# A change to a kernel

A Trainium2 kernel in raw Bass. Each change is traced through the code before it is run; then its result is given, and at the end why.

## The inputs

From the reference program:

~~~python
kernel_name = 'mk_dlrm_tower_d1_rec_r8_5b49fd'
~~~

The reference program's inputs, by name, type and shape:

~~~text
dense_ctx: float32 [512, 16]
ids: int32 [512, 32]
tbl_0: float32 [12500, 64]
tbl_1: float32 [125000, 64]
tbl_2: float32 [1000, 64]
tbl_3: float32 [12500, 64]
tbl_4: float32 [125000, 64]
tbl_5: float32 [1250, 64]
tbl_6: float32 [12500, 64]
tbl_7: float32 [1250, 64]
tbl_8: float32 [12500, 64]
tbl_9: float32 [125000, 64]
tbl_10: float32 [1250, 64]
tbl_11: float32 [1000, 64]
tbl_12: float32 [1000, 64]
tbl_13: float32 [1000, 64]
tbl_14: float32 [12500, 64]
tbl_15: float32 [1000, 64]
tbl_16: float32 [1250, 64]
tbl_17: float32 [1250, 64]
tbl_18: float32 [12500, 64]
tbl_19: float32 [1250, 64]
tbl_20: float32 [12500, 64]
tbl_21: float32 [1000, 64]
tbl_22: float32 [1250, 64]
tbl_23: float32 [1250, 64]
tbl_24: float32 [12500, 64]
tbl_25: float32 [1000, 64]
tbl_26: float32 [1000, 64]
tbl_27: float32 [1000, 64]
tbl_28: float32 [1250, 64]
tbl_29: float32 [1000, 64]
tbl_30: float32 [1000, 64]
tbl_31: float32 [1000, 64]
W_top1: float32 [272, 512]
b_top1: float32 [512]
W_top2: float32 [512, 256]
b_top2: float32 [256]
W_top3: float32 [256, 1]
L0_rec_W0: float32 [128, 1024]
L0_rec_b0: float32 [128]
L0_rec_W1: float32 [128, 2048]
L0_rec_b1: float32 [128]
L0_rec_W2: float32 [128, 2048]
L0_rec_b2: float32 [128]
~~~

## The kernel

This version passes the check below. Parts that the changes do not touch are left out, as marked.

~~~python
from contextlib import ExitStack
import concourse.bass as bass
from concourse import mybir
FP32 = mybir.dt.float32
INT32 = mybir.dt.int32
ALU = mybir.AluOpType
ACT = mybir.ActivationFunctionType
B, NF, K = 512, 32, 64
C = 64
P = 128
DENSE = 16
BANK = 512
GROUPS = B // P
TILES = 8
SMP = 2 * TILES
STEPS = B // SMP
IN_GROUP = P // SMP
QUARTERS = 4
FQ = NF // QUARTERS
PAIRS_OF_STEPS = STEPS // 2
LOOKUP_PAIRS = PAIRS_OF_STEPS - QUARTERS
PF = NF // 2
E8 = PF // 2
WIDE, TOP, LOW, CROSS = E8 * NF, E8 * PF, E8 * E8, E8 * PF
ONE, X_ALL = 0, 1
WIDE_A = X_ALL + NF
LOW_A = WIDE_A + WIDE
CR = LOW_A + LOW
TOP_B = CR + CROSS
LOW_B = TOP_B + TOP
X_A2 = LOW_B + LOW
COLS = X_A2 + PF
PAIRCOLS = X_A2 - WIDE_A
TW = PF + WIDE + LOW
A_FROM, B_FROM = X_ALL + PF, CR
BLOCKS = ((WIDE_A, 0, E8, 0, NF), (LOW_A, E8, E8, E8, E8), (CR, E8, E8, PF, PF),
          (TOP_B, PF, E8, PF, PF), (LOW_B, PF + E8, E8, PF + E8, E8))
NCH = PAIRCOLS // P
LOT = 4
LOTS = 2 * NCH
LOTS_AFTER = {0: 0, 1: 1, 3: 2, 4: 3, 6: 4}
H_AFTER = {2: (0,), 4: (1,), 5: (2,), 7: (3, 4)}
H1_ORDER = (2, 3, 0, 1)
SLOTS = 4
NS = 1 + NF
G1COLS, G0COLS = PF * SMP, NS * SMP // 4
KEEP = G1COLS + G0COLS
EARLY_GROUPS = GROUPS - 1
EARLY = EARLY_GROUPS * NF * C // KEEP
def dlrm_tower(nc, dense_ctx, ids, tables, W_top1, b_top1, W_top2, b_top2, W_top3,
               W0, b0, W1, b1, W2, b2, y_out):
    ctx = ExitStack()
    with ctx:
        def sb(name, shape, dt=FP32):
            return ctx.enter_context(nc.sbuf_tensor(name, shape, dt))
        def ps(name, shape):
            return ctx.enter_context(nc.psum_tensor(name, shape, FP32))
        def sem(name):
            return ctx.enter_context(nc.semaphore(name))
        XCOLS, PCOLS = GROUPS * NF * C, TILES * COLS
        xp = sb("xp", [P, XCOLS + 2 * PCOLS])
        X_rows = xp[:, 0:XCOLS].rearrange("p (u s) -> p u s", s=C)
        PX = [xp[:, XCOLS + e * PCOLS:XCOLS + (e + 1) * PCOLS].rearrange("p (t c) -> p t c", t=TILES)
              for e in range(2)]
        T_flat = sb("T_sb", [P, SMP * PF * NF])
        T_sb = T_flat[:, :].rearrange("p (h t z y) -> p h t z y", h=2, t=TILES, z=PF)
        PT = sb("PT", [P, SLOTS, BANK])
        E_q = sb("E_q", [P, FQ, K])
        H_sb = sb("H_sb", [P, BANK])
        H_T = sb("H_T", [P, TILES, C])
# ... lines 71 to 74 left out
        V_T = sb("V_T", [P, 4, P])
        b1_all = sb("b1_all", [P, C])
        W0T = sb("W0T", [P, NCH, C])
# ... lines 78 to 80 left out
        ident = sb("ident", [P, P])
# ... lines 82 to 97 left out
        W0_sym = T_flat[0:C, 7168:7168 + PAIRCOLS]
# ... lines 99 to 110 left out
        kept_out = nc.dram_tensor("kept_out", [STEPS, P, KEEP], FP32, kind="Internal").ap()
        psT = ps("psT", [P, 4, BANK])
        psP = ps("psP", [P, 2, BANK])
        psH = ps("psH", [P, BANK])
# ... lines 115 to 117 left out
        w0_in, w1_in, w2_in = sem("w0_in"), sem("w1_in"), sem("w2_in")
# ... lines 119 to 122 left out
        w0_sym = sem("w0_sym")
        zb_ready = sem("zb_ready")
        w_tr = sem("w_tr")
        w_evac = sem("w_evac")
        first_rows = [sem(f"first_rows{q}") for q in range(QUARTERS)]
        rows_in = sem("rows_in")
        lookups_begun = sem("lookups_begun")
        x_tr = sem("x_tr")
        x_evac = sem("x_evac")
        blocks_0 = sem("blocks_0")
        px_ready = sem("px_ready")
        px_used = sem("px_used")
        p_tr = sem("p_tr")
        lot_evac = [sem(f"lot_evac{k}") for k in range(2)]
        p_used = sem("p_used")
        h_evac = sem("h_evac")
        h_tr = sem("h_tr")
        ht_ready = sem("ht_ready")
        t_ready = sem("t_ready")
        a_evac = sem("a_evac")
        b_evac = sem("b_evac")
        mirrored = sem("mirrored")
        g1_kept = sem("g1_kept")
        g0_evac = sem("g0_evac")
        kept_sent = sem("kept_sent")
        kept_free = sem("kept_free")
        turns = sem("turns")
        g2_ready = sem("g2_ready")
        g2_evac = sem("g2_evac")
# ... lines 152 to 154 left out
        h1_ready, h1_evac = sem("h1_ready"), sem("h1_evac")
        h2_ready, h2_evac = sem("h2_ready"), sem("h2_evac")
        y_ready, y_evac, y_sent = sem("y_ready"), sem("y_evac"), sem("y_sent")
        W_BANKS = 4 + 4 + 4 + 3
        SMALL = 13
        block = ctx.enter_context(nc.Block())
        @block.sync
        def _(sp):
            sp.dma_start(ids_0[:, :], ids[0:P, :]).then_inc(ids0_in, 16)
            sp.dma_start(W1_raw.rearrange("p i z -> p (i z)"), W1).then_inc(w1_in, 16)
            sp.dma_start(W0_raw.rearrange("p i z -> p (i z)"), W0).then_inc(w0_in, 16)
            sp.dma_start(W2_raw.rearrange("p i z -> p (i z)"), W2).then_inc(w2_in, 16)
            sp.dma_start(d_raw, dense_ctx.rearrange("(g p) d -> p g d", p=P)).then_inc(w2_in, 16)
            sp.dma_start(b1_all[:, :], b1[0:C].unsqueeze(0).broadcast_to([P, C])).then_inc(b1_in, 16)
            for r in (slice(0, C), slice(C, P)):
                sp.dma_start(b0_col[r, :], b0[0:C].unsqueeze(1)).then_inc(small_in, 16)
                sp.dma_start(zb[r, 0:1], b0[C:P].unsqueeze(1)).then_inc(small_in, 16)
                sp.dma_start(zb[r, 1:2], b1[C:P].unsqueeze(1)).then_inc(small_in, 16)
            sp.dma_start(zb[:, 2:3], b2.unsqueeze(1)).then_inc(small_in, 16)
            sp.dma_start(Wt1[:, :, :], W_top1[0:2 * P, :].rearrange("(a p) n -> p a n", p=P)).then_inc(small_in, 16)
            sp.dma_start(Wt1d[:, :], W_top1[2 * P:2 * P + DENSE, :]).then_inc(small_in, 16)
            sp.dma_start(Wt2[:, :, :], W_top2.rearrange("(a p) n -> p a n", p=P)).then_inc(small_in, 16)
            sp.dma_start(Wt3[:, :], W_top3.rearrange("(a p) o -> p (a o)", p=P),
                         allow_slow_non_contiguous=True).then_inc(small_in, 16)
            sp.dma_start(bt1[:, :], b_top1.rearrange("(m p) -> p m", p=P),
                         allow_slow_non_contiguous=True).then_inc(small_in, 16)
            sp.dma_start(bt2[:, :], b_top2.rearrange("(m p) -> p m", p=P),
                         allow_slow_non_contiguous=True).then_inc(small_in, 16)
            sp.sem_inc(kept_free, 2)
            def send(n, e):
                sp.wait_ge(g1_kept, n + 1)
                sp.dma_start(kept_out[bass.ds(n, 1), :, :].rearrange("a p c -> (a p) c"), kept[:, e, :])\
                  .then_inc(kept_sent, 16)
                sp.wait_ge(kept_sent, 16 * (n + 1))
                sp.sem_inc(kept_free, 1)
            def fetch(n0, n1):
                sp.dma_start(G01[:, n0:n1, :], kept_out[n0:n1].rearrange("n p c -> p n c")).then_inc(g01_in, 16)
            early_pairs = EARLY_GROUPS * QUARTERS
            with sp.Fori(0, early_pairs) as r:
                for e in range(2):
                    send(2 * r + e, e)
            sp.wait_ge(px_ready, 2 * early_pairs)
            fetch(0, EARLY)
            with sp.Fori(early_pairs, PAIRS_OF_STEPS - 1) as r:
                for e in range(2):
                    send(2 * r + e, e)
            send(STEPS - 2, 0)
            sp.wait_ge(px_ready, STEPS)
            sp.wait_ge(px_used, STEPS - 1)
            fetch(EARLY, STEPS - 1)
            send(STEPS - 1, 1)
            fetch(STEPS - 1, STEPS)
            sp.wait_ge(y_evac, 1)
            sp.dma_start(y_out.rearrange("b o -> o b"), y_sb).then_inc(y_sent, 16)
            sp.wait_ge(y_sent, 16)
        @block.gpsimd
        def _(pool):
            nc.gpsimd.memset(ident[:, :], 0.0).then_inc(identity, 1)
            pool.wait_ge(identity, 1)
            nc.gpsimd.affine_select(out=ident[:, :], in_=ident[:, :], compare_op=ALU.not_equal, fill=1.0,
                                    base=0, pattern=[[-1, P]], channel_multiplier=1).then_inc(identity, 1)
            pool.wait_ge(ids0_in, 16)
            for z in range(NF):
                nc.gpsimd.indirect_dma_start(
                    out=E_0[:, z, :], out_offset=None, in_=tables[z],
                    in_offset=bass.IndirectOffsetOnAxis(ap=ids_0[:, z:z + 1], axis=0),
                ).then_inc(first_rows[z // FQ], 16)
            def lookups(g, q):
                pool.wait_ge(x_tr, QUARTERS * g + q)
                pool.sem_inc(lookups_begun, 1)
                if q == 0:
                    pool.dma_start(ids_g[:, :], ids[bass.ds(g * P, P), :]).then_inc(idsg_in, 16)
                    pool.wait_ge(idsg_in, 16 * g)
                    pool.sem_inc(lookups_begun, 1)
                for z in range(FQ * q, FQ * q + FQ):
                    nc.gpsimd.indirect_dma_start(
                        out=E_q[:, z - FQ * q, :], out_offset=None, in_=tables[z],
                        in_offset=bass.IndirectOffsetOnAxis(ap=ids_g[:, z:z + 1], axis=0),
                    ).then_inc(rows_in, 16)
            with pool.Fori(1, GROUPS) as g:
                for q in range(QUARTERS):
                    lookups(g, q)
        @block.tensor
        def _(pe):
            mm = nc.tensor.matmul
            def transposed_to(out, rows, first, eye):
                n = rows.shape[1]
                return mm(out[first:first + n], rows, eye, start=True, stop=True, tile_position=(0, first))
            def x_transposes(rows, bank):
                for a in range(FQ):
                    for h in range(2):
                        last = transposed_to(psP[:, bank, C * a:C * a + C], rows[:, a, :], C * h,
                                             ident[:, C * h:C * h + C])
                last.then_inc(x_tr, 1)
            def lot_transposes(m, e, c, lot):
                if c:
                    pe.wait_ge(lot_evac[lot], NCH * m + c)
                c0 = WIDE_A + P * c
                for a in range(LOT):
                    last = nc.tensor.transpose(psP[:, lot, P * a:P * a + P],
                                               PX[e][:, lot * LOT + a, c0:c0 + P], ident[:, :])
                last.then_inc(p_tr, 1)
            def h_matmuls(m, e, c):
                k = 2 * c
                for lot in range(2):
                    pe.wait_ge(lot_evac[lot], NCH * m + c + 1)
                for lot in range(2):
                    last = mm(psH[C * lot:C * lot + C, :], W0T[:, c, :],
                              PT[:, (LOTS * e + k + lot) % SLOTS, :],
                              start=(c == 0), stop=(c == NCH - 1), tile_position=(0, C * lot))
                last.then_inc(p_used, 1)
            def h_transposes(m):
                pe.wait_ge(h_evac, m + 1)
                for a in range(LOT):
                    last = nc.tensor.transpose(psT[:, 0, P * a:P * a + P], H_sb[:, P * a:P * a + P],
                                               ident[:, :])
                last.then_inc(h_tr, 1)
            count = [0]
            def next_bank():
                k = count[0]
                count[0] += 1
                if k >= 4:
                    pe.wait_ge(w_evac, k - 3)
                return psT[:, k % 4, :]
            pe.wait_ge(identity, 2)
            pe.wait_ge(w1_in, 16)
            def rows_to_xt(q):
                pe.wait_ge(first_rows[q], 16 * FQ)
                if q >= 2:
                    pe.wait_ge(x_evac, q - 1)
                x_transposes(E_0[:, FQ * q:FQ * q + FQ, :], q % 2)
# ... lines 286 to 296 left out
            for y in range(0, NF, 8):
                bank = next_bank()
                for a in range(8):
                    for j in range(4):
                        last = transposed_to(bank[:, C * a:C * a + C], W0_raw[:, :, y + a], NF * j, ident[:, C:P])
                last.then_inc(w_tr, 1)
            rows_to_xt(1)
            pe.wait_ge(w2_in, 32)
            for y in range(0, PF, 4):
                bank = next_bank()
                for a in range(4):
                    for part in range(2):
                        last = transposed_to(bank[:, P * a:P * a + P], W2_raw[:, 0:C, PF * part + y + a],
                                             C * part, ident[:, :])
                last.then_inc(w_tr, 1)
            bank = next_bank()
            for g in range(GROUPS):
                last = nc.tensor.transpose(bank[0:DENSE, P * g:P * g + P], d_raw[:, g, :], ident[:, :])
            last.then_inc(w_tr, 1)
            pe.wait_ge(w0_sym, 1)
            bank = next_bank()
            for c in range(NCH):
                last = nc.tensor.transpose(bank[:, C * c:C * c + C], W0_sym[:, P * c:P * c + P], ident[0:C, 0:C])
            last.then_inc(w_tr, 1)
            rows_to_xt(2)
            pe.wait_ge(v_raw, 1)
            bank = next_bank()
            for j in range(4):
                last = transposed_to(bank[:, 0:P], V_raw, NF * j, ident[:, :])
            last.then_inc(w_tr, 1)
            rows_to_xt(3)
            pe.wait_ge(w_evac, W_BANKS)
            for c in range(NCH):
                pe.wait_ge(blocks_0, (1, 1, 2, 3, 4)[c])
                for lot in range(2):
                    lot_transposes(0, 0, c, lot)
                if c:
                    h_matmuls(0, 0, c - 1)
            h_matmuls(0, 0, NCH - 1)
            h_transposes(0)
            pe.wait_ge(px_ready, 1)
            pe.wait_ge(small_in, 16 * SMALL)
            pe.sem_inc(g2_ready, 1)
            def step(n, e, lookups, last_step):
                m, f = n + 1, 1 - e
                if lookups:
                    pe.wait_ge(rows_in, 8 * FQ * (n + 2))
                    pe.wait_ge(lot_evac[1], NCH * (n + 1))
                    x_transposes(E_q, 1)
                pe.wait_ge(ht_ready, 2 * (n + 1))
                pe.wait_ge(g0_evac, n + 1)
                for t in range(TILES):
                    if t >= 2:
                        pe.wait_ge(a_evac, TILES * n + t - 1)
                        pe.wait_ge(b_evac, TILES * n + t - 1)
                    if t != 1:
                        pe.sem_inc(turns, 1)
# ... lines 354 to 364 left out
                    if t in LOTS_AFTER:
                        if t == 0:
                            pe.wait_ge(px_ready, m + 1)
                            if lookups:
                                pe.wait_ge(x_evac, QUARTERS + n // 2 + 1)
                        for lot in range(2):
                            lot_transposes(m, f, LOTS_AFTER[t], lot)
                def g0():
                    pe.wait_ge(g2_evac, n + 1)
                    pe.wait_ge(a_evac, TILES * (n + 1))
                    pe.wait_ge(b_evac, TILES * (n + 1))
                    g2(1)
                    for t in range(TILES):
                        for h in range(2):
                            x = PX[e][C * h:C * h + C, t, ONE:ONE + NS]
                            j, q = t % 4, t // 4
                            last = mm(psT[NF * j:NF * j + NF, 2 + h, NS * q:NS * q + NS], x[:, 1:], x,
                                      start=True, stop=True, tile_position=(C * h, NF * j))
                    last.then_inc(px_used, 1)
                done = [0]
                def g2(count):
                    for z in range(done[0], min(PF, done[0] + count)):
                        if z == E8:
                            pe.wait_ge(mirrored, 2 * (n + 1))
                            pe.sem_inc(turns, 1)
                        for part in range(2):
                            last = mm(psG[C * part:C * part + C, 0:SMP * PF], W1c[:, z, :],
                                      T_sb[:, :, :, z, PF * part:PF * part + PF].rearrange("p h t y -> p (h t) y"),
                                      start=(z == 0), stop=(z == PF - 1), tile_position=(0, C * part))
                        done[0] = z + 1
                        if z == PF - 1:
                            last.then_inc(g2_ready, 1)
                g0()
                if not last_step:
                    g2(2)
                    h_transposes(m)
                g2(PF)
            def pair(r, lookups, last_pair=False):
                step(2 * r, 0, lookups, False)
                step(2 * r + 1, 1, False, last_pair)
            with pe.Fori(0, LOOKUP_PAIRS) as r:
                pair(r, True)
            with pe.Fori(LOOKUP_PAIRS, PAIRS_OF_STEPS - 1) as r:
                pair(r, False)
# ... lines 409 to 430 left out
            last.then_inc(z0_ready, 1)
            def h1_parts(m, first):
                cols = slice(P * m, P * m + P)
                if first:
                    mm(psT[:, m, :], Wt1[:, 1, cols], zB, start=True, stop=False)
                    mm(psT[:, m, :], Wt1d[:, cols], dT[:, :], start=False, stop=False)
                else:
                    mm(psT[:, m, :], Wt1[:, 0, cols], zA, start=False, stop=True).then_inc(h1_ready, 1)
            pe.wait_ge(zb_evac, 1)
            for m in (2, 3):
# ... lines 441 to 458 left out
        def _(act):
            copy = nc.scalar.copy
            k = 0
            def weights():
                act.wait_ge(w_tr, k + 1)
                return psT[:, k % 4, :]
            for z in range(0, PF, 4):
                bank = weights().rearrange("p (a o) -> p a o", a=4)
                copy(W1c[:, z:z + 4, :], bank[:, :, 0:C])
                copy(W1h[:, z:z + 4, :], bank[:, :, C:P]).then_inc(w_evac, 1)
                k += 1
            act.wait_ge(zeroed, 1)
            for y in range(0, NF, 8):
                bank = weights().rearrange("p (a o) -> p a o", a=8)
                for j in range(4):
                    r = slice(NF * j, NF * j + NF)
                    last = copy(W0z[r, y:y + 8, j % 2, :], bank[r])
                last.then_inc(w_evac, 1)
                k += 1
            for y in range(0, PF, 4):
                copy(W2c[:, y:y + 4, :], weights().rearrange("p (a o) -> p a o", a=4)).then_inc(w_evac, 1)
                k += 1
            bank = weights()
            for g in range(GROUPS):
                cols = slice(P * g, P * g + P)
                last = copy(dT[:, cols].rearrange("d (n h t) -> d h n t", h=2, t=TILES),
                            bank[0:DENSE, cols].rearrange("d (h n t) -> d h n t", h=2, t=TILES))
            last.then_inc(w_evac, 1)
            k += 1
            copy(W0T[:, :, :], weights()[:, 0:C * NCH].rearrange("p (c i) -> p c i", i=C)).then_inc(w_evac, 1)
            k += 1
            bank = weights()
            for j in range(4):
                r = slice(NF * j, NF * j + NF)
                last = copy(V_T[r, j, :], bank[r, 0:P])
            last.then_inc(w_evac, 1)
            act.wait_ge(small_in, 16 * SMALL)
            def lot_copy(m, e, c, lot):
                act.wait_ge(p_tr, LOTS * m + 2 * c + lot + 1)
                if not (isinstance(m, int) and m == 0 and c < 2):
                    act.wait_ge(p_used, NCH * m + c - 1)
                copy(PT[:, (LOTS * e + 2 * c + lot) % SLOTS, :], psP[:, lot, :]).then_inc(lot_evac[lot], 1)
            def h_copies(m):
                act.wait_ge(p_used, NCH * (m + 1))
                nc.scalar.activation(H_sb[:, :], psH[:, :], ACT.Identity, bias=b0_col[:, :])\
                    .then_inc(h_evac, 1)
                act.wait_ge(h_tr, m + 1)
                for lot in range(2):
                    copy(H_T[:, LOT * lot:LOT * lot + LOT, :],
                         psT[:, 0, :].rearrange("p (a l i) -> p a l i", l=2, i=C)[:, :, lot, :])\
                        .then_inc(ht_ready, 1)
            for c in range(NCH):
                for lot in range(2):
                    lot_copy(0, 0, c, lot)
            h_copies(0)
            act.sem_inc(g2_evac, 1)
            def step(n, e, last_step):
                act.wait_ge(g2_ready, n + 1)
                act.wait_ge(kept_free, n + 1)
                G1 = kept[:, e, 0:G1COLS].rearrange("p (z h t) -> p h t z", z=PF, h=2)
                own, other = slice(C, P), slice(0, C)
                for t in range(TILES):
                    act.wait_ge(t_ready, TILES * n + t + 1)
                    pair = psT[own, 2 * (t % 2):2 * (t % 2) + 2, :]
                    cross = pair[:, :, 0:CROSS].rearrange("p h (z y) -> p h z y", z=E8)
                    low0 = CROSS + TOP
                    copy(T_sb[other, :, t, E8:PF, PF:NF], cross)
                    copy(T_sb[own, :, t, :, E8:PF], cross.rearrange("p h z y -> p h y z"))
                    copy(T_sb[own, :, t, 0:E8, PF:NF],
                         pair[:, :, CROSS:low0].rearrange("p h (z y) -> p h z y", z=E8))
                    copy(T_sb[own, :, t, E8:PF, PF + E8:NF],
                         pair[:, :, low0:low0 + LOW].rearrange("p h (z y) -> p h z y", z=E8))
                    copy(G1[own, :, t, :], pair[:, :, TW - PF:TW]).then_inc(b_evac, 1)
                    if not last_step and t in LOTS_AFTER:
                        lot_copy(n + 1, 1 - e, LOTS_AFTER[t], 1)
                if not last_step:
                    h_copies(n + 1)
                act.wait_ge(g2_ready, n + 2)
                copy(G2_sb[:, :, bass.ds(n * SMP, SMP)],
                     psG[:, 0:SMP * PF].rearrange("p (s y) -> p y s", y=PF)).then_inc(g2_evac, 1)
            with act.Fori(0, PAIRS_OF_STEPS - 1) as r:
                for e in range(2):
                    step(2 * r + e, e, False)
            step(STEPS - 2, 0, False)
            step(STEPS - 1, 1, True)
            act.wait_ge(zb_ready, 1)
            ident_plus = ACT.Identity
            act.wait_ge(z2_ready, 1)
            nc.scalar.activation(zB, psH[:, :], ident_plus, bias=zb64[:, 2:3]).then_inc(zb_evac, 1)
            act.wait_ge(z1_ready, 1)
            for half in range(2):
                r = slice(C * half, C * half + C)
                cols = slice(B // 2 * half, B // 2 * half + B // 2)
                nc.scalar.activation(zA[C:P, cols], psP[r, 0, 0:B // 2], ident_plus,
                                     bias=zb64[r, 1:2]).then_inc(za_evac, 1)
            act.wait_ge(z0_ready, 1)
            for j in range(4):
                r = slice(C * (j % 2), C * (j % 2) + C)
                nc.scalar.activation(zA[0:C, j:B:4], psT[r, j // 2, 0:P], ident_plus,
                                     bias=zb64[r, 0:1]).then_inc(za_evac, 1)
            for k, m in enumerate(H1_ORDER):
                act.wait_ge(h1_ready, k + 1)
                nc.scalar.activation(h1[:, m, :], psT[:, m, :], ACT.Relu, bias=bt1[:, m:m + 1])\
                    .then_inc(h1_evac, 1)
            act.wait_ge(h2_ready, 1)
            for m in range(2):
                nc.scalar.activation(h2[:, m, :], psP[:, m, :], ACT.Relu, bias=bt2[:, m:m + 1])\
                    .then_inc(h2_evac, 1)
            act.wait_ge(y_ready, 1)
            for g in range(GROUPS):
                cols = slice(P * g, P * g + P)
                last = copy(y_sb[:, cols].rearrange("o (h n t) -> o h n t", h=2, t=TILES),
                            psH[0:1, cols].rearrange("o (n h t) -> o h n t", h=2, t=TILES))
            last.then_inc(y_evac, 1)
        @block.vector
        def _(dve):
            tt = nc.vector.tensor_tensor
            cp = nc.vector.tensor_copy
            nc.vector.memset(V_T[:, :, :], 0.0)
            nc.vector.memset(W0z[:, :, :, :], 0.0).then_inc(zeroed, 1)
            dve.wait_ge(w0_in, 16)
            w0 = W0_raw[0:C, :, :]
            def weights_of(col, z, nz, y, ny, folded, width):
                out = W0_sym[:, col - WIDE_A:col - WIDE_A + nz * width].rearrange("p (z y) -> p z y", z=nz)
                out = out[:, :, width - ny:width] if folded else out[:, :, 0:ny]
                a = w0[:, z:z + nz, y:y + ny]
                if folded:
                    return tt(out, a, w0[:, y:y + ny, z:z + nz].rearrange("p y z -> p z y"), ALU.add)
                return cp(out, a)
            weights_of(WIDE_A, 0, E8, 0, E8, False, NF)
            weights_of(WIDE_A, 0, E8, E8, NF - E8, True, NF)
            weights_of(LOW_A, E8, E8, E8, E8, False, E8)
            weights_of(CR, E8, E8, PF, PF, True, PF)
            weights_of(TOP_B, PF, E8, PF, E8, False, PF)
            weights_of(TOP_B, PF, E8, PF + E8, E8, True, PF)
            weights_of(LOW_B, PF + E8, E8, PF + E8, E8, False, E8).then_inc(w0_sym, 1)
            dve.wait_ge(w2_in, 32)
            dve.wait_ge(b1_in, 16)
            tt(W2_b1, W2_raw, b1_all[:, :].unsqueeze(2).broadcast_to([P, C, NF]), ALU.mult).then_inc(v_products, 1)
            dve.wait_ge(v_products, 1)
            nc.vector.tensor_reduce(V_raw, W2_b1.rearrange("p i z -> p z i"), mybir.AxisListType.X, ALU.add)\
                .then_inc(v_raw, 1)
            dve.wait_ge(small_in, 16 * SMALL)
            nc.vector.tensor_scalar_mul(zb64[:, :], zb[:, :], float(K)).then_inc(zb_ready, 1)
            def x_copy(bank, out):
                cp(out, psP[:, bank, :].rearrange("p (a s) -> p a s", a=FQ)).then_inc(x_evac, 1)
            def xt(first_row, first_tile, z, n):
                return X_rows[:, bass.ds(first_row + z, n), bass.ds(first_tile, TILES)]\
                    .rearrange("p z t -> p t z")
            def outer(e, first_row, first_tile, block, y0, ny):
                col, z, nz, y, width = block
                return tt(PX[e][:, :, col:col + nz * width]
                          .rearrange("p t (z y) -> p t z y", z=nz)[:, :, :, y0 - y:y0 - y + ny],
                          xt(first_row, first_tile, z, nz).unsqueeze(3).broadcast_to([P, TILES, nz, ny]),
                          xt(first_row, first_tile, y0, ny).unsqueeze(2).broadcast_to([P, TILES, nz, ny]),
                          ALU.mult)
            def x_of(e, first_row, first_tile):
                cp(PX[e][:, :, X_ALL:X_ALL + NF], xt(first_row, first_tile, 0, NF))
                return cp(PX[e][:, :, X_A2:COLS], xt(first_row, first_tile, 0, PF))
            def products(e, first_row, first_tile):
                for block in BLOCKS:
                    outer(e, first_row, first_tile, block, block[3], block[4])
                x_of(e, first_row, first_tile).then_inc(px_ready, 1)
            for e in range(2):
                nc.vector.memset(PX[e][:, :, ONE:ONE + 1], 1.0)
            for q in range(QUARTERS):
                dve.wait_ge(x_tr, q + 1)
                x_copy(q % 2, X_rows[:, FQ * q:FQ * q + FQ, :])
                dve.wait_ge(x_evac, q + 1)
                for block in BLOCKS:
                    if block[3] <= FQ * q < block[3] + block[4]:
                        last = outer(0, 0, 0, block, FQ * q, FQ)
                        if q == QUARTERS - 1:
                            last.then_inc(blocks_0, 1)
            x_of(0, 0, 0).then_inc(px_ready, 1)
            dve.sem_inc(g0_evac, 1)
            products(1, 0, TILES)
            def lot_copy(m, e, c):
                dve.wait_ge(p_tr, LOTS * m + 2 * c + 1)
                dve.wait_ge(p_used, NCH * m + c - 1)
                cp(PT[:, (LOTS * e + 2 * c) % SLOTS, :], psP[:, 0, :]).then_inc(lot_evac[0], 1)
            def step(n, e, last_step):
                dve.wait_ge(g2_ready, n + 1)
                dve.wait_ge(kept_free, n + 1)
                G1 = kept[:, e, 0:G1COLS].rearrange("p (z h t) -> p h t z", z=PF, h=2)
                own, other = slice(0, C), slice(C, P)
                for t in range(TILES):
                    dve.wait_ge(t_ready, TILES * n + t + 1)
                    pair = psT[own, 2 * (t % 2):2 * (t % 2) + 2, :]
                    wide = pair[:, :, PF:PF + WIDE].rearrange("p h (z y) -> p h z y", z=E8)
                    cp(T_sb[own, :, t, 0:E8, :], wide)
                    cp(T_sb[other, :, t, :, 0:E8], wide[:, :, :, PF:NF].rearrange("p h z y -> p h y z"))
                    cp(T_sb[own, :, t, E8:PF, E8:PF],
                       pair[:, :, PF + WIDE:TW].rearrange("p h (z y) -> p h z y", z=E8))
                    cp(G1[own, :, t, :], pair[:, :, 0:PF]).then_inc(a_evac, 1)
                    if not last_step and t in LOTS_AFTER:
                        lot_copy(n + 1, 1 - e, LOTS_AFTER[t])
                dve.wait_ge(a_evac, TILES * (n + 1))
                dve.wait_ge(b_evac, TILES * (n + 1))
                T = T_flat[:, :].rearrange("p (s z y) -> p s z y", s=SMP, z=PF)
                for part in range(2):
                    r = slice(C * part, C * part + C)
                    y0, y1, y2 = PF * part, PF * part + E8, PF * part + PF
                    cp(T[r, :, E8:PF, y0:y1], T[r, :, 0:E8, y1:y2].rearrange("p s z y -> p s y z"))\
                        .then_inc(mirrored, 1)
                dve.wait_ge(px_used, n + 1)
                cp(kept[:, e, G1COLS:KEEP].rearrange("p (y h q) -> p h q y", y=NS, h=2),
                   psT[:, 2:4, 0:2 * NS].rearrange("p h (q y) -> p h q y", y=NS)).then_inc(g0_evac, 1)
            def kept_done(n):
                dve.wait_ge(g0_evac, n + 2)
                dve.sem_inc(g1_kept, 1)
            def pair(r, lookups, more):
                first_row = dve.snap(((r + 1) // QUARTERS) * NF) if more else 0
                first_tile = dve.snap(((r + 1) % QUARTERS) * 2 * TILES) if more else 0
                for e in range(2):
                    if lookups and e == 0:
                        dve.wait_ge(x_tr, QUARTERS + r + 1)
                        x_copy(1, X_rows[:, bass.ds((r + QUARTERS) * FQ, FQ), :])
                    step(2 * r + e, e, e == 1 and not more)
                    if more:
                        if lookups and e == 0:
                            dve.wait_ge(x_evac, QUARTERS + r + 1)
                        products(e, first_row, first_tile + TILES * e)
                    kept_done(2 * r + e)
            with dve.Fori(0, LOOKUP_PAIRS) as r:
# ... lines 684 to 687 left out
_TABLES = [f"tbl_{f}" for f in range(NF)]
_INS = ["dense_ctx", "ids", *_TABLES, "W_top1", "b_top1", "W_top2", "b_top2", "W_top3",
        "L0_rec_W0", "L0_rec_b0", "L0_rec_W1", "L0_rec_b1", "L0_rec_W2", "L0_rec_b2"]
def kernel(**inputs):
# ... lines 692 to 697 left out
    for name in _INS:
        a = _np.ascontiguousarray(inputs[name])
        arrays[f"in_{name}"] = a
        aps[name] = nc.dram_tensor(f"in_{name}", a.shape, _mybir.dt.from_np(a.dtype), kind="ExternalInput").ap()
    y = nc.dram_tensor("y", [B, 1], _mybir.dt.float32, kind="ExternalOutput").ap()
# ... lines 703 to 709 left out
~~~

## The check

Each version is built for the chip and then run in the instruction-level simulator with its race detector on. The run must end, and the outputs must be finite and agree with the reference within bounds. A version can fail by a data race, a semaphore race, a deadlock, NaN or inf, wrong values, a read of memory that it has not written, or a refusal by the build. The simulator fills memory that was never written with NaN and refuses most reads of bytes that still belong to an earlier tile.

## Change 1, to the kernel above

~~~diff
--- before.py
+++ after.py
@@ -20,27 +20,32 @@
 PAIRS_OF_STEPS = STEPS // 2
 LOOKUP_PAIRS = PAIRS_OF_STEPS - QUARTERS
 PF = NF // 2
-E8 = PF // 2
-WIDE, TOP, LOW, CROSS = E8 * NF, E8 * PF, E8 * E8, E8 * PF
+E8, E4 = PF // 2, PF // 4
+A_BLOCKS = ((0, E4, 0, NF), (E4, E4, E4, NF - E4), (E8, E4, E8, E8), (E8 + E4, E4, E8 + E4, E4))
+CROSS_BLOCK = (E8, E8, PF, PF)
+B_BLOCKS = tuple((PF + E4 * k, E4, PF + E4 * k, PF - E4 * k) for k in range(4))
+BLOCKS = A_BLOCKS + (CROSS_BLOCK,) + B_BLOCKS
 ONE, X_ALL = 0, 1
-WIDE_A = X_ALL + NF
-LOW_A = WIDE_A + WIDE
-CR = LOW_A + LOW
-TOP_B = CR + CROSS
-LOW_B = TOP_B + TOP
-X_A2 = LOW_B + LOW
+PAIRS = X_ALL + NF
+def columns_of(blocks):
+    return sum(nz * ny for _, nz, _, ny in blocks)
+FIRST = {block: PAIRS + columns_of(BLOCKS[:k]) for k, block in enumerate(BLOCKS)}
+PAIRCOLS = columns_of(BLOCKS)
+X_A2 = PAIRS + PAIRCOLS
 COLS = X_A2 + PF
-PAIRCOLS = X_A2 - WIDE_A
-TW = PF + WIDE + LOW
-A_FROM, B_FROM = X_ALL + PF, CR
-BLOCKS = ((WIDE_A, 0, E8, 0, NF), (LOW_A, E8, E8, E8, E8), (CR, E8, E8, PF, PF),
-          (TOP_B, PF, E8, PF, PF), (LOW_B, PF + E8, E8, PF + E8, E8))
-NCH = PAIRCOLS // P
+TW = PF + columns_of(A_BLOCKS)
+A_FROM, B_FROM = X_ALL + PF, FIRST[CROSS_BLOCK]
+CHUNKS = [(P * c, min(P, PAIRCOLS - P * c)) for c in range(-(-PAIRCOLS // P))]
+NCH = len(CHUNKS)
+LACKS = ((E4, 0, E4), (E8, 0, E8), (E8 + E4, E8, E4))
 LOT = 4
 LOTS = 2 * NCH
 LOTS_AFTER = {0: 0, 1: 1, 3: 2, 4: 3, 6: 4}
 H_AFTER = {2: (0,), 4: (1,), 5: (2,), 7: (3, 4)}
+LOT_0_BY_DVE = (0, 2, 4)
 H1_ORDER = (2, 3, 0, 1)
+LAST_Y = [block for block in BLOCKS if block[2] + block[3] == NF]
+BLOCKS_0_FOR = [sum(FIRST[block] - PAIRS < first + size for block in LAST_Y) for first, size in CHUNKS]
 SLOTS = 4
 NS = 1 + NF
 G1COLS, G0COLS = PF * SMP, NS * SMP // 4
@@ -141,7 +146,7 @@
         t_ready = sem("t_ready")
         a_evac = sem("a_evac")
         b_evac = sem("b_evac")
-        mirrored = sem("mirrored")
+        filled_in = [sem(f"filled_in{k}") for k in range(3)]
         g1_kept = sem("g1_kept")
         g0_evac = sem("g0_evac")
         kept_sent = sem("kept_sent")
@@ -158,6 +163,14 @@
         W_BANKS = 4 + 4 + 4 + 3
         SMALL = 13
         block = ctx.enter_context(nc.Block())
+        def fill_in(copy, k):
+            z, y, count = LACKS[k]
+            T = T_flat[:, :].rearrange("p (s z y) -> p s z y", s=SMP, z=PF)
+            for part in range(2):
+                r, y0 = slice(C * part, C * part + C), PF * part
+                copy(T[r, :, z:z + count, y0 + y:y0 + y + count],
+                     T[r, :, y:y + count, y0 + z:y0 + z + count].rearrange("p s z y -> p s y z"))\
+                    .then_inc(filled_in[k], 1)
         @block.sync
         def _(sp):
             sp.dma_start(ids_0[:, :], ids[0:P, :]).then_inc(ids0_in, 16)
@@ -249,18 +262,23 @@
             def lot_transposes(m, e, c, lot):
                 if c:
                     pe.wait_ge(lot_evac[lot], NCH * m + c)
-                c0 = WIDE_A + P * c
+                    pe.sem_inc(turns, 1)
+                first, size = CHUNKS[c]
                 for a in range(LOT):
-                    last = nc.tensor.transpose(psP[:, lot, P * a:P * a + P],
-                                               PX[e][:, lot * LOT + a, c0:c0 + P], ident[:, :])
+                    last = nc.tensor.transpose(psP[0:size, lot, P * a:P * a + P],
+                                               PX[e][:, lot * LOT + a, PAIRS + first:PAIRS + first + size],
+                                               ident[:, :])
                 last.then_inc(p_tr, 1)
             def h_matmuls(m, e, c):
                 k = 2 * c
                 for lot in range(2):
                     pe.wait_ge(lot_evac[lot], NCH * m + c + 1)
+                if CHUNKS[c][1] < P:
+                    pe.sem_inc(turns, 1)
+                r = slice(0, CHUNKS[c][1])
                 for lot in range(2):
-                    last = mm(psH[C * lot:C * lot + C, :], W0T[:, c, :],
-                              PT[:, (LOTS * e + k + lot) % SLOTS, :],
+                    last = mm(psH[C * lot:C * lot + C, :], W0T[r, c, :],
+                              PT[r, (LOTS * e + k + lot) % SLOTS, :],
                               start=(c == 0), stop=(c == NCH - 1), tile_position=(0, C * lot))
                 last.then_inc(p_used, 1)
             def h_transposes(m):
@@ -315,8 +333,9 @@
             last.then_inc(w_tr, 1)
             pe.wait_ge(w0_sym, 1)
             bank = next_bank()
-            for c in range(NCH):
-                last = nc.tensor.transpose(bank[:, C * c:C * c + C], W0_sym[:, P * c:P * c + P], ident[0:C, 0:C])
+            for c, (first, size) in enumerate(CHUNKS):
+                last = nc.tensor.transpose(bank[0:size, C * c:C * c + C], W0_sym[:, first:first + size],
+                                           ident[0:C, 0:C])
             last.then_inc(w_tr, 1)
             rows_to_xt(2)
             pe.wait_ge(v_raw, 1)
@@ -327,7 +346,7 @@
             rows_to_xt(3)
             pe.wait_ge(w_evac, W_BANKS)
             for c in range(NCH):
-                pe.wait_ge(blocks_0, (1, 1, 2, 3, 4)[c])
+                pe.wait_ge(blocks_0, BLOCKS_0_FOR[c])
                 for lot in range(2):
                     lot_transposes(0, 0, c, lot)
                 if c:
@@ -384,9 +403,9 @@
                 done = [0]
                 def g2(count):
                     for z in range(done[0], min(PF, done[0] + count)):
-                        if z == E8:
-                            pe.wait_ge(mirrored, 2 * (n + 1))
-                            pe.sem_inc(turns, 1)
+                        for k, lack in enumerate(LACKS):
+                            if z == lack[0]:
+                                pe.wait_ge(filled_in[k], 2 * (n + 1))
                         for part in range(2):
                             last = mm(psG[C * part:C * part + C, 0:SMP * PF], W1c[:, z, :],
                                       T_sb[:, :, :, z, PF * part:PF * part + PF].rearrange("p h t y -> p (h t) y"),
@@ -485,7 +504,10 @@
                             bank[0:DENSE, cols].rearrange("d (h n t) -> d h n t", h=2, t=TILES))
             last.then_inc(w_evac, 1)
             k += 1
-            copy(W0T[:, :, :], weights()[:, 0:C * NCH].rearrange("p (c i) -> p c i", i=C)).then_inc(w_evac, 1)
+            bank = weights()
+            for c, (first, size) in enumerate(CHUNKS):
+                last = copy(W0T[0:size, c, :], bank[0:size, C * c:C * c + C])
+            last.then_inc(w_evac, 1)
             k += 1
             bank = weights()
             for j in range(4):
@@ -497,11 +519,13 @@
                 act.wait_ge(p_tr, LOTS * m + 2 * c + lot + 1)
                 if not (isinstance(m, int) and m == 0 and c < 2):
                     act.wait_ge(p_used, NCH * m + c - 1)
-                copy(PT[:, (LOTS * e + 2 * c + lot) % SLOTS, :], psP[:, lot, :]).then_inc(lot_evac[lot], 1)
-            def h_copies(m):
+                r = slice(0, CHUNKS[c][1])
+                copy(PT[r, (LOTS * e + 2 * c + lot) % SLOTS, :], psP[r, lot, :]).then_inc(lot_evac[lot], 1)
+            def h_copy(m):
                 act.wait_ge(p_used, NCH * (m + 1))
                 nc.scalar.activation(H_sb[:, :], psH[:, :], ACT.Identity, bias=b0_col[:, :])\
                     .then_inc(h_evac, 1)
+            def h_t_copies(m):
                 act.wait_ge(h_tr, m + 1)
                 for lot in range(2):
                     copy(H_T[:, LOT * lot:LOT * lot + LOT, :],
@@ -510,7 +534,8 @@
             for c in range(NCH):
                 for lot in range(2):
                     lot_copy(0, 0, c, lot)
-            h_copies(0)
+            h_copy(0)
+            h_t_copies(0)
             act.sem_inc(g2_evac, 1)
             def step(n, e, last_step):
                 act.wait_ge(g2_ready, n + 1)
@@ -520,19 +545,27 @@
                 for t in range(TILES):
                     act.wait_ge(t_ready, TILES * n + t + 1)
                     pair = psT[own, 2 * (t % 2):2 * (t % 2) + 2, :]
-                    cross = pair[:, :, 0:CROSS].rearrange("p h (z y) -> p h z y", z=E8)
-                    low0 = CROSS + TOP
-                    copy(T_sb[other, :, t, E8:PF, PF:NF], cross)
-                    copy(T_sb[own, :, t, :, E8:PF], cross.rearrange("p h z y -> p h y z"))
-                    copy(T_sb[own, :, t, 0:E8, PF:NF],
-                         pair[:, :, CROSS:low0].rearrange("p h (z y) -> p h z y", z=E8))
-                    copy(T_sb[own, :, t, E8:PF, PF + E8:NF],
-                         pair[:, :, low0:low0 + LOW].rearrange("p h (z y) -> p h z y", z=E8))
+                    for block in (CROSS_BLOCK,) + B_BLOCKS:
+                        z, nz, y, ny = block
+                        first = FIRST[block] - B_FROM
+                        here = pair[:, :, first:first + nz * ny].rearrange("p h (z y) -> p h z y", z=nz)
+                        if z < PF:
+                            copy(T_sb[other, :, t, z:z + nz, y:y + ny], here)
+                            copy(T_sb[own, :, t, :, z:z + nz], here.rearrange("p h z y -> p h y z"))
+                        else:
+                            copy(T_sb[own, :, t, z - PF:z - PF + nz, y:y + ny], here)
                     copy(G1[own, :, t, :], pair[:, :, TW - PF:TW]).then_inc(b_evac, 1)
                     if not last_step and t in LOTS_AFTER:
-                        lot_copy(n + 1, 1 - e, LOTS_AFTER[t], 1)
+                        c = LOTS_AFTER[t]
+                        for lot in range(c in LOT_0_BY_DVE, 2):
+                            lot_copy(n + 1, 1 - e, c, lot)
                 if not last_step:
-                    h_copies(n + 1)
+                    h_copy(n + 1)
+                act.wait_ge(a_evac, TILES * (n + 1))
+                act.wait_ge(b_evac, TILES * (n + 1))
+                fill_in(copy, 1)
+                if not last_step:
+                    h_t_copies(n + 1)
                 act.wait_ge(g2_ready, n + 2)
                 copy(G2_sb[:, :, bass.ds(n * SMP, SMP)],
                      psG[:, 0:SMP * PF].rearrange("p (s y) -> p y s", y=PF)).then_inc(g2_evac, 1)
@@ -578,20 +611,17 @@
             nc.vector.memset(W0z[:, :, :, :], 0.0).then_inc(zeroed, 1)
             dve.wait_ge(w0_in, 16)
             w0 = W0_raw[0:C, :, :]
-            def weights_of(col, z, nz, y, ny, folded, width):
-                out = W0_sym[:, col - WIDE_A:col - WIDE_A + nz * width].rearrange("p (z y) -> p z y", z=nz)
-                out = out[:, :, width - ny:width] if folded else out[:, :, 0:ny]
-                a = w0[:, z:z + nz, y:y + ny]
-                if folded:
-                    return tt(out, a, w0[:, y:y + ny, z:z + nz].rearrange("p y z -> p z y"), ALU.add)
-                return cp(out, a)
-            weights_of(WIDE_A, 0, E8, 0, E8, False, NF)
-            weights_of(WIDE_A, 0, E8, E8, NF - E8, True, NF)
-            weights_of(LOW_A, E8, E8, E8, E8, False, E8)
-            weights_of(CR, E8, E8, PF, PF, True, PF)
-            weights_of(TOP_B, PF, E8, PF, E8, False, PF)
-            weights_of(TOP_B, PF, E8, PF + E8, E8, True, PF)
-            weights_of(LOW_B, PF + E8, E8, PF + E8, E8, False, E8).then_inc(w0_sym, 1)
+            for block in BLOCKS:
+                z, nz, y, ny = block
+                first = FIRST[block] - PAIRS
+                out = W0_sym[:, first:first + nz * ny].rearrange("p (z y) -> p z y", z=nz)
+                both = nz if y == z else 0
+                if both:
+                    last = cp(out[:, :, 0:both], w0[:, z:z + nz, y:y + both])
+                if both < ny:
+                    last = tt(out[:, :, both:ny], w0[:, z:z + nz, y + both:y + ny],
+                       w0[:, y + both:y + ny, z:z + nz].rearrange("p y z -> p z y"), ALU.add)
+            last.then_inc(w0_sym, 1)
             dve.wait_ge(w2_in, 32)
             dve.wait_ge(b1_in, 16)
             tt(W2_b1, W2_raw, b1_all[:, :].unsqueeze(2).broadcast_to([P, C, NF]), ALU.mult).then_inc(v_products, 1)
@@ -606,8 +636,9 @@
                 return X_rows[:, bass.ds(first_row + z, n), bass.ds(first_tile, TILES)]\
                     .rearrange("p z t -> p t z")
             def outer(e, first_row, first_tile, block, y0, ny):
-                col, z, nz, y, width = block
-                return tt(PX[e][:, :, col:col + nz * width]
+                z, nz, y, width = block
+                first = FIRST[block]
+                return tt(PX[e][:, :, first:first + nz * width]
                           .rearrange("p t (z y) -> p t z y", z=nz)[:, :, :, y0 - y:y0 - y + ny],
                           xt(first_row, first_tile, z, nz).unsqueeze(3).broadcast_to([P, TILES, nz, ny]),
                           xt(first_row, first_tile, y0, ny).unsqueeze(2).broadcast_to([P, TILES, nz, ny]),
@@ -617,7 +648,7 @@
                 return cp(PX[e][:, :, X_A2:COLS], xt(first_row, first_tile, 0, PF))
             def products(e, first_row, first_tile):
                 for block in BLOCKS:
-                    outer(e, first_row, first_tile, block, block[3], block[4])
+                    outer(e, first_row, first_tile, block, block[2], block[3])
                 x_of(e, first_row, first_tile).then_inc(px_ready, 1)
             for e in range(2):
                 nc.vector.memset(PX[e][:, :, ONE:ONE + 1], 1.0)
@@ -626,8 +657,9 @@
                 x_copy(q % 2, X_rows[:, FQ * q:FQ * q + FQ, :])
                 dve.wait_ge(x_evac, q + 1)
                 for block in BLOCKS:
-                    if block[3] <= FQ * q < block[3] + block[4]:
-                        last = outer(0, 0, 0, block, FQ * q, FQ)
+                    y0, y1 = max(block[2], FQ * q), min(block[2] + block[3], FQ * q + FQ)
+                    if y0 < y1:
+                        last = outer(0, 0, 0, block, y0, y1 - y0)
                         if q == QUARTERS - 1:
                             last.then_inc(blocks_0, 1)
             x_of(0, 0, 0).then_inc(px_ready, 1)
@@ -636,7 +668,8 @@
             def lot_copy(m, e, c):
                 dve.wait_ge(p_tr, LOTS * m + 2 * c + 1)
                 dve.wait_ge(p_used, NCH * m + c - 1)
-                cp(PT[:, (LOTS * e + 2 * c) % SLOTS, :], psP[:, 0, :]).then_inc(lot_evac[0], 1)
+                r = slice(0, CHUNKS[c][1])
+                cp(PT[r, (LOTS * e + 2 * c) % SLOTS, :], psP[r, 0, :]).then_inc(lot_evac[0], 1)
             def step(n, e, last_step):
                 dve.wait_ge(g2_ready, n + 1)
                 dve.wait_ge(kept_free, n + 1)
@@ -645,22 +678,21 @@
                 for t in range(TILES):
                     dve.wait_ge(t_ready, TILES * n + t + 1)
                     pair = psT[own, 2 * (t % 2):2 * (t % 2) + 2, :]
-                    wide = pair[:, :, PF:PF + WIDE].rearrange("p h (z y) -> p h z y", z=E8)
-                    cp(T_sb[own, :, t, 0:E8, :], wide)
-                    cp(T_sb[other, :, t, :, 0:E8], wide[:, :, :, PF:NF].rearrange("p h z y -> p h y z"))
-                    cp(T_sb[own, :, t, E8:PF, E8:PF],
-                       pair[:, :, PF + WIDE:TW].rearrange("p h (z y) -> p h z y", z=E8))
+                    for block in A_BLOCKS:
+                        z, nz, y, ny = block
+                        first = FIRST[block] - A_FROM
+                        here = pair[:, :, first:first + nz * ny].rearrange("p h (z y) -> p h z y", z=nz)
+                        cp(T_sb[own, :, t, z:z + nz, y:y + ny], here)
+                        if y + ny > PF:
+                            cp(T_sb[other, :, t, :, z:z + nz],
+                               here[:, :, :, PF - y:ny].rearrange("p h z y -> p h y z"))
                     cp(G1[own, :, t, :], pair[:, :, 0:PF]).then_inc(a_evac, 1)
-                    if not last_step and t in LOTS_AFTER:
+                    if not last_step and LOTS_AFTER.get(t) in LOT_0_BY_DVE:
                         lot_copy(n + 1, 1 - e, LOTS_AFTER[t])
                 dve.wait_ge(a_evac, TILES * (n + 1))
                 dve.wait_ge(b_evac, TILES * (n + 1))
-                T = T_flat[:, :].rearrange("p (s z y) -> p s z y", s=SMP, z=PF)
-                for part in range(2):
-                    r = slice(C * part, C * part + C)
-                    y0, y1, y2 = PF * part, PF * part + E8, PF * part + PF
-                    cp(T[r, :, E8:PF, y0:y1], T[r, :, 0:E8, y1:y2].rearrange("p s z y -> p s y z"))\
-                        .then_inc(mirrored, 1)
+                fill_in(cp, 0)
+                fill_in(cp, 2)
                 dve.wait_ge(px_used, n + 1)
                 cp(kept[:, e, G1COLS:KEEP].rearrange("p (y h q) -> p h q y", y=NS, h=2),
                    psT[:, 2:4, 0:2 * NS].rearrange("p h (q y) -> p h q y", y=NS)).then_inc(g0_evac, 1)
~~~

### Trace

1. Hunks in order.
 - Constants: BLOCKS become (z, nz, y, ny), PAIRCOLS, COLS, TW, CHUNKS, LACKS, LOT_0_BY_DVE, BLOCKS_0_FOR.
 - `mirrored` becomes `filled_in[0..2]`; new helper `fill_in` on T_flat.
 - PE: chunk size in `lot_transposes`, `h_matmuls` and the W0 transposes; more `turns`; `blocks_0` counts; `g2` waits on three semaphores.
 - ACT: W0T copied per chunk; `lot_copy` by rows; `h_copies` split; block copies into T_sb; lot 0 of chunks 1 and 3; `fill_in(copy, 1)`.
 - DVE: W0_sym loop, `outer`, first-step quarters, `lot_copy`, block copies, `fill_in` 0 and 2.

2. Sizes. A blocks: 128+112+32+16 = 288; cross 128; B blocks 64+48+32+16 = 160; PAIRCOLS = 576. FIRST−PAIRS = 0, 128, 240, 272, 288, 416, 480, 528, 560. CHUNKS are four of 128 and one of 64, so NCH stays 5 and LOTS 10. TW = 16+288 = 304. A_FROM = 17, ending at 321; B_FROM = 33+288 = 321, ending at 625 = COLS. Both windows agree, and 304 fp32 fits a bank of 512. PCOLS falls from 5512 to 5000.

3. Do the weights match the products? Both use z-major, then y, at the same FIRST. For y == z the first nz columns are copied and the rest folded: block (4,4,4,28) copies y 4..7 and folds 8..31. Inside a diagonal square both orders exist as columns; outside, only one. (12,4,12,4) and (28,4,28,4) only copy, with `last` set by that copy. The cross has both = 0 and folds all 16. Every pair is counted once.

4. First-step products. Rows of z are present before use: B1 (z 20..23) gets y 20..23 at q = 2 and 24..31 at q = 3. At q = 3, seven blocks increment `blocks_0`, in BLOCKS order: A0, A1, cross, B0..B3. LAST_Y is the same list. Chunk ends 128, 256, 384, 512, 576 give 1, 2, 3, 5, 7. Chunk 1 also holds the first 16 columns of A2, finished at q = 1 ahead of those increments on DVE's strict FIFO. Seven increments meet the largest wait.

5. Partial chunk. The transpose has a stationary [128,64] and moving ident [128,128], giving psP[0:64], which is what the copy reads. `h_matmuls` reads W0T[0:64,4] and PT[0:64], K = 64, at rows 0 and columns 0 or 64, a legal tile start. W0T rows 64..127 of chunk 4 are unwritten and unread. psH still starts at c = 0 and stops at c = 4 in separate quadrants per lot.

6. Is every T_sb element written before `g2` reads it?
 - Lower half: DVE writes [0:4,0:32], [4:8,4:32], [8:12,8:16], [12:16,12:16]; ACT writes [8:16,16:32].
 - Upper half: DVE's transposes write columns 0..3 and 4..7 (PF−y = 16, then 12, so y 16..31); ACT writes columns 8..15, then [0:4,16:32], [4:8,20:32], [8:12,24:32], [12:16,28:32].
 - Missing in the lower half: [4:8,0:4], [8:16,0:8], [12:16,8:12]; upper the same plus 16 in y. LACKS names exactly these, and the sources [0:4,4:8], [0:8,8:16], [8:12,12:16] were all written directly, not by another fill.

 PE waits at z = 4, 8, 12. z = 12 needs fills 1 and 2, both waited by then; z = 0..3 needs none.

7. Does `fill_in` race? ACT now has its own `a_evac` and `b_evac` waits at TILES*(n+1), and DVE keeps its own. The three destinations are disjoint from each other and from all sources. Each `filled_in[k]` has one engine and two increments per step: n = 0 gives 2, n = 15 gives 32, n = 31 gives 64, as `2 * (n + 1)` asks. The next step's T writes wait `g2_ready` n+2, incremented after z = 15 and hence after all three waits. `g2(1)` and `g2(2)` read only z 0..2 alongside the fills, which write z ≥ 4.

8. Does removing `turns` at z = 8 expose a read? `pe.wait_ge(filled_in[k], ...)` still precedes the matmul in PE's stream. Its stationary W1c is constant and the guarded T_sb is the moving operand; the Trainium skill's tensor engine page lets only LDWEIGHTS be pulled ahead and keeps MATMULs in program order. No printed line waits on `turns`, so the extra increments satisfy nothing.

9. Lot 0 now alternates. `range(c in LOT_0_BY_DVE, 2)` gives lot 1 only for c = 0, 2, 4 and both lots for c = 1, 3; DVE takes 0, 2, 4. So each pair has one writer. Can the two incrementers of `lot_evac[0]` pass each other? For m = 1: DVE makes 6; PE waits 6 before chunk 1's transposes; their `p_tr` 13 releases ACT, which makes 7; PE waits 7 before chunk 2, whose `p_tr` 15 releases DVE for 8; then ACT 9, DVE 10. `h_matmuls` of c = 4 waits 10 before the next c = 0. Each increment is chained to its predecessor, including ACT's 5 in the setup before DVE's 6.

10. PT slots and the psP bank. Slots for e = 1: c = 0 uses 2,3; prior c = 3 (e = 0) also used 2,3, and the wait is p_used ≥ 5m−1, so c = 3 is consumed. Chunk 1 waits 5m, covering c = 4. Bank 0 is rewritten only after `lot_evac[0]`.

11. Deadlock. At t = 4 ACT's chunk 3 copy waits p_used 5m+2, given by h_matmuls(1) at PE's t = 4, which needs only chunk 1, copied at ACT's t = 1. Chunk 4 transposes at t = 6 need chunk 3, copied at t = 4. After t = 7: ACT `h_copy`, then fill 1, then `h_t_copies`. PE does `g0`, `g2(2)`, `h_transposes` (needs only `h_evac`), then waits fills. ACT's fill needs a_evac, b_evac, not g2's end. Could `h_t_copies` before the fills matter? It comes after fill 1, so `h_tr` cannot block z = 8. In the last step both h parts are skipped together and the fill remains.

12. Deciding lines partly left out: the matmuls of lines 354 to 364 and the buffer views of 82 to 110. The visible W0_sym spans 7168..7744 of 8192. If G01 starts at xp, its 31·388 = 12028 columns stay under the start of PX[1] at 13192; that start is an assumption.

13. Weighing: the riskiest new access is the shared `lot_evac[0]` with ACT reading psP bank 0; `pe.wait_ge(lot_evac[lot], NCH * m + c)` before each next transpose closes it. The T coverage, the chunk counts and the split fills all close. The remaining risk is in unseen aliases and removed names. The forecast is a pass.

Verdict before the run: it passes the check (chance of passing: 84 in 100).

### Result

The version passed the check.

## Why change 1 passed

A near version failed with a data race:

~~~text
RaceCondition: Single-core race (core 0)
READ(T_sb) without proper synchronization with prior op WRITE(T_sb) which is DVE instruction #3, but this READ is only synchronized with DVE instructions through #2.
Prior Instruction I-2790 : DVE TensorCopy wait:S[w0_in]>=16 out=[dt.float32@T_sb_set+7168:[[8192, 64], [32, 4], [1, 4]]] in=[dt.float32@T_sb_set:[[8192, 64], [32, 4], [1, 4]]] 
Current Instruction I-668 :  PE Matmult wait:S[w_evac]>=10 out=[dt.float32@psT_set+512:[[2048, 128], [1, 64]]] in=[dt.float32@ident_set:[[128, 64], [1, 64]], dt.float32@T_sb_set+7168:[[8192, 64], [1, 128]]] start_tensor_calc=True stop_tensor_calc=True is_transpose=True tile_size=(64, 128) tile_position=(0, 0) 
~~~

From that version to this one:

~~~diff
--- before.py
+++ after.py
@@ -612,5 +612,4 @@
             dve.wait_ge(w0_in, 16)
             w0 = W0_raw[0:C, :, :]
-            last_product = PAIRS
             for block in BLOCKS:
                 z, nz, y, ny = block
@@ -619,9 +618,9 @@
                 both = nz if y == z else 0
                 if both:
-                    cp(out[:, :, 0:both], w0[:, z:z + nz, y:y + both])
+                    last = cp(out[:, :, 0:both], w0[:, z:z + nz, y:y + both])
                 if both < ny:
-                    tt(out[:, :, both:ny], w0[:, z:z + nz, y + both:y + ny],
+                    last = tt(out[:, :, both:ny], w0[:, z:z + nz, y + both:y + ny],
                        w0[:, y + both:y + ny, z:z + nz].rearrange("p y z -> p z y"), ALU.add)
-            dve.sem_inc(w0_sym, 1)
+            last.then_inc(w0_sym, 1)
             dve.wait_ge(w2_in, 32)
             dve.wait_ge(b1_in, 16)
~~~

The place that could most easily break is the handoff of `W0_sym` from DVE to PE. The rewritten weight loop ends with `last.then_inc(w0_sym, 1)`, and PE takes `pe.wait_ge(w0_sym, 1)` before transposing `W0_sym`. `last` is the final copy, for block (28, 4, 28, 4). Its increment fires when that DVE instruction completes, and DVE is a strict FIFO, so all earlier weight writes are covered.

The near version instead had `dve.sem_inc(w0_sym, 1)`, tied to no weight write. Its message names the pair: DVE TensorCopy #3, whose 4 by 4 output at T_sb+7168 is the first copy of block (0, 4, 0, 32), against a PE transpose reading the same columns. PE was ordered only through #2. That is likely the `W0z` memset carrying `zeroed`, which ACT awaits before the copies behind `w_evac`; the transpose waits `w_evac` at 10.

The deciding rule is the Trainium skill's PSUM page: put the increment on the producing instruction, since sequencer operations wait only for dispatch; the message agrees.

The other risks close too. `blocks_0` gets seven increments for a largest wait of 7, LACKS names exactly the unwritten T_sb squares, and `lot_evac` is awaited before each later chunk's transposes and, for the last chunk, in `h_matmuls`, so its two incrementers on lot 0 cannot pass each other.

The trace in hindsight. The forecast was right. Steps 4, 6, 7 and 9 carried it: product counts, T_sb coverage, fill order and the shared `lot_evac[0]`. The gap is in step 3: it noted `last` "set by that copy" yet never tested `last.then_inc(w0_sym, 1)` against the PE transpose; in its place the near version had the `dve.sem_inc(w0_sym, 1)` that failed. Step 12 rested on an assumed start for G01, and step 11 on the left-out placing of `h_matmuls` after each tile. The pass settles both doubts for the simulator; a chip was not run.

To carry over. When a chain of producer calls is rewritten as a loop, check that the completion increment still hangs on the last producing engine instruction and is not a separate `sem_inc` with no covering wait or drain before it, which does not show that the writes have landed.
